# A change to a kernel

A Trainium2 kernel in Tile for eight cores. Each change is traced through the code before it is run; then its result is given, and at the end why.

## The inputs

From the reference program:

~~~python
kernel_name = 'mk_seq_preln_d1_jaxref_r4_3fe075'
~~~

The reference program's inputs, by name, type and shape, before any split over the cores:

~~~text
L0_attn_inputs: bfloat16 [16, 512, 256]
L0_attn_W_qkv: bfloat16 [256, 4096]
L0_attn_W_out: bfloat16 [2048, 256]
L0_ffn_U1: bfloat16 [256, 64]
L0_ffn_V1: bfloat16 [64, 1024]
L0_ffn_b1: bfloat16 [1024]
L0_ffn_U2: bfloat16 [1024, 64]
L0_ffn_V2: bfloat16 [64, 256]
L0_ffn_b2: bfloat16 [256]
~~~

## The kernel

This version passes the check below.

~~~python
import math
import numpy as np
import concourse.bass as bass
import concourse.tile as tile
from concourse import mybir
from concourse.libnrt import PhysicalAddress
from concourse.replica_groups import get_dma_mask_from_physical, logical_to_physical_core_id
FP = mybir.dt.float32
BF = mybir.dt.bfloat16
ACT = mybir.ActivationFunctionType
ALU = mybir.AluOpType
NB, S, D = 2, 512, 256
NH, NKV, HD = 32, 16, 64
NG = 8
EPS = 1e-5
def input_shard_spec():
    return {"L0_attn_inputs": (("core_a", "core_b", "hbm"), None, None)}
def _slopes():
    base = 2.0 ** (-(2.0 ** (-(math.log2(NH) - 3))))
    return (base ** np.arange(1, NH + 1, dtype=np.float32)).astype(np.float32)
def kernel(tc: tile.TileContext, ins: dict, outs: list) -> None:
    nc = tc.nc
    x_in = ins["L0_attn_inputs"]
    wqkv = ins["L0_attn_W_qkv"]
    wout = ins["L0_attn_W_out"]
    out = outs[0]
    slopes = _slopes()
    p = np.arange(128, dtype=np.float32)
    bias_np = np.zeros((128, NH * 4), np.float32)
    for h in range(NH):
        for d in range(4):
            bias_np[:, h * 4 + d] = slopes[h] * (p - 56.0 - 128.0 * d)
    bias_dr = nc.inline_tensor(bias_np, name="alibi_bias_tab")
    cst_dr = nc.inline_tensor(np.eye(128, dtype=np.float32), name="const_tab")
    from contextlib import ExitStack
    with ExitStack() as es:
        cpool = es.enter_context(tc.tile_pool(name="cpool", bufs=1))
        wpool = es.enter_context(tc.tile_pool(name="wpool", bufs=1))
        qkpool = es.enter_context(tc.tile_pool(name="qkpool", bufs=3))
        apool = es.enter_context(tc.tile_pool(name="apool", bufs=1))
        spool = es.enter_context(tc.tile_pool(name="spool", bufs=2))
        ppool = es.enter_context(tc.tile_pool(name="ppool", bufs=4))
        fpool = es.enter_context(tc.tile_pool(name="fpool", bufs=2))
        ps_sc = es.enter_context(tc.tile_pool(name="ps_sc", bufs=2, space=bass.MemoryType.PSUM))
        ps_r = es.enter_context(tc.tile_pool(name="ps_r", bufs=4, space=bass.MemoryType.PSUM))
        x_sb = cpool.tile([128, 8, D], BF, name="x_sb")
        for b in range(2):
            eng = (nc.sync, nc.scalar)[b]
            eng.dma_start(out=x_sb[:, b * 4 : b * 4 + 4, :], in_=x_in[b, :, :].rearrange("(t p) d -> p t d", p=128))
        ident = cpool.tile([128, 128], BF, name="ident")
        nc.gpsimd.dma_start(out=ident[:], in_=cst_dr[:, :])
        btab = cpool.tile([128, NH * 4], FP, name="btab")
        nc.gpsimd.dma_start(out=btab[:], in_=bias_dr[:, :])
        nhalf = cpool.tile([128, 8], FP, name="nhalf")
        nc.gpsimd.memset(nhalf[:], -0.5)
        wq = wpool.tile([128, 4, 2048], BF, name="wq", offset=0)
        wk = wpool.tile([128, 4, 1024], BF, name="wk", offset=16384)
        wv = wpool.tile([128, 4, 1024], BF, name="wv", offset=24576)
        def load_w(dst, n0, n1, c0, eng):
            for half in range(2):
                eng.dma_start(
                    out=dst[64 * half : 64 * half + 64, :, n0:n1],
                    in_=wqkv[:, c0 + n0 : c0 + n1].rearrange("(c p) n -> p c n", p=64),
                )
        load_w(wk, 0, 256, 2048, nc.scalar)
        load_w(wq, 0, 256, 0, nc.sync)
        load_w(wv, 0, 256, 3072, nc.scalar)
        load_w(wq, 256, 2048, 0, nc.sync)
        load_w(wk, 256, 1024, 2048, nc.sync)
        load_w(wv, 256, 1024, 3072, nc.sync)
        wo = cpool.tile([128, 24, D], BF, name="wo")
        for half in range(2):
            nc.sync.dma_start(
                out=wo[64 * half : 64 * half + 64, :, :], in_=wout[0 : 24 * HD, :].rearrange("(h p) n -> p h n", p=64)
            )
        wo2 = cpool.tile([128, 2, 2, D], BF, name="wo2")
        for gg in range(2):
            for s in range(2):
                r0 = (24 + 4 * gg + 2 * s) * HD
                nc.sync.dma_start(
                    out=wo2[64 * s : 64 * s + 64, gg, :, :], in_=wout[r0 : r0 + 2 * HD, :].rearrange("(r p) n -> p r n", p=64)
                )
        u1 = cpool.tile([128, 2, 64], BF, name="u1")
        nc.sync.dma_start(out=u1[:], in_=ins["L0_ffn_U1"][:, :].rearrange("(k p) r -> p k r", p=128))
        v1 = cpool.tile([65, 1024], BF, name="v1")
        nc.sync.dma_start(out=v1[0:64, :], in_=ins["L0_ffn_V1"][:, :])
        nc.sync.dma_start(out=v1[64:65, :], in_=ins["L0_ffn_b1"][:].rearrange("(o n) -> o n", o=1))
        u2 = cpool.tile([128, 8, 64], BF, name="u2")
        nc.sync.dma_start(out=u2[:], in_=ins["L0_ffn_U2"][:, :].rearrange("(f p) r -> p f r", p=128))
        v2 = cpool.tile([65, D], BF, name="v2")
        nc.sync.dma_start(out=v2[0:64, :], in_=ins["L0_ffn_V2"][:, :])
        nc.sync.dma_start(out=v2[64:65, :], in_=ins["L0_ffn_b2"][:].rearrange("(o n) -> o n", o=1))
        def ln_stats(src, ntile, tag):
            mv = spool.tile([128, ntile, 2], FP, name="mv_" + tag)
            for i in range(ntile):
                st = spool.tile([128, 6], FP, name="st_" + tag)
                nc.vector.bn_stats(out=st[:], in_=src(i))
                nc.vector.bn_aggr(out=mv[:, i, :], in_=st[:])
            rs = spool.tile([128, ntile], FP, name="rs_" + tag)
            ve = spool.tile([128, ntile], FP, name="ve_" + tag)
            nc.vector.tensor_scalar(out=ve[:], in0=mv[:, :, 1], scalar1=EPS, scalar2=None, op0=ALU.add)
            nc.gpsimd.tensor_tensor(out=rs[:], in0=ve[:], in1=nhalf[:, 0:ntile], op=ALU.pow)
            return mv, rs
        def ln_apply(src, ntile, dst, mv, rs):
            for i in range(ntile):
                nc.vector.tensor_scalar(
                    out=dst(i), in0=src(i), scalar1=mv[:, i, 0:1], scalar2=rs[:, i : i + 1],
                    op0=ALU.subtract, op1=ALU.mult,
                )
        def ln(src, ntile, dst, tag):
            ln_apply(src, ntile, dst, *ln_stats(src, ntile, tag))
        xn = cpool.tile([128, 8, D], BF, name="xn")
        xnT = cpool.tile([128, 4, S], BF, name="xnT")
        pt1 = [ps_r.tile([128, 2, S], BF, name="pt%d" % i, tag="rot") for i in range(2)]
        for b in range(2):
            ln(lambda i: x_sb[:, b * 4 + i, :], 4, lambda i: xn[:, b * 4 + i, :], "ln1")
            lo, hi = 64 * b, 64 * b + 64
            for t in range(4):
                for c in range(4):
                    nc.tensor.transpose(
                        out=pt1[c // 2][lo:hi, c % 2, t * 128 : (t + 1) * 128],
                        in_=xn[:, b * 4 + t, c * 64 : c * 64 + 64], identity=ident,
                    )
        nc.vector.tensor_copy(out=xnT[:, 0:2, :], in_=pt1[0][:])
        nc.scalar.copy(out=xnT[:, 2:4, :], in_=pt1[1][:])
        qk, vt, wg = {}, {}, {}
        def reorder(g, lo_eng, hi_eng):
            t = qkpool.tile([128, 4, 3, 2, 64], BF, name="wg", tag="wg", bufs=2)
            wg[g] = t
            kv = wk[64:128, :, g * 128 : (g + 1) * 128].rearrange("p c (s n) -> p c s n", n=64)
            for s in range(2):
                hi_eng(out=t[64:128, :, 2, s, :], in_=kv[:, :, 1 - s, :])
            for s in range(2):
                w = wq[:, :, g * 256 + s * 128 : g * 256 + s * 128 + 128].rearrange("p c (r n) -> p c r n", n=64)
                lo_eng(out=t[0:64, :, 0:2, s, :], in_=w[0:64])
                hi_eng(out=t[64:128, :, 0:2, 1 - s, :], in_=w[64:128])
        def proj_qk(g, r):
            if g not in qk:
                qk[g] = qkpool.tile([128, 3, 2, S], BF, name="qk", tag="qk")
            pb = [ps_r.tile([128, S], FP, name="pqk%d" % i, tag="rot") for i in range(2)]
            def step(c0, c1):
                for c in range(c0, c1):
                    for hf in range(2):
                        lo, hi = 64 * hf, 64 * hf + 64
                        if r == 2 and hf == 0:
                            w = wk[lo:hi, c, g * 128 : (g + 1) * 128]
                        else:
                            w = wg[g][lo:hi, c, r, :, :].rearrange("p s n -> p (s n)")
                        nc.tensor.matmul(pb[hf][:], lhsT=w, rhs=xnT[lo:hi, c, :], start=(c == 0), stop=(c == 3))
            step(0, 2)
            yield
            step(2, 4)
            for hf in range(2):
                eng = nc.scalar.copy if g == 0 and hf == 1 and r != 1 else nc.vector.tensor_copy
                eng(out=qk[g][:, r, hf, :], in_=pb[hf][:])
            yield
        def proj_v(g):
            vt[g] = qkpool.tile([128, 2, 4, 2, 65], BF, name="vt", tag="vt", bufs=4)
            nc.gpsimd.memset(vt[g][:, :, :, :, 64:65], 1.0)
            pb = [ps_r.tile([128, 4, 128], FP, name="pv%d" % i, tag="rot") for i in range(2)]
            def step(t0, t1):
                for t in range(t0, t1):
                    for c in range(4):
                        for hf in range(2):
                            lo, hi = 64 * hf, 64 * hf + 64
                            nc.tensor.matmul(
                                pb[hf][:, t, :], lhsT=xnT[lo:hi, c, t * 128 : (t + 1) * 128],
                                rhs=wv[lo:hi, c, g * 128 : (g + 1) * 128], start=(c == 0), stop=(c == 3),
                            )
            step(0, 2)
            yield
            step(2, 4)
            for hf in range(2):
                nc.vector.tensor_copy(
                    out=vt[g][:, hf, :, :, 0:64], in_=pb[hf][:].rearrange("p t (a n) -> p t a n", n=64)
                )
            yield
        def proj(g):
            yield from proj_qk(g, 2)
            yield from proj_qk(g, 0)
            yield from proj_qk(g, 1)
            yield from proj_v(g)
        def layout(i0, i1):
            spans, idx, o = {}, {}, 0
            for d in range(4):
                js = [j for j in range(4) if i0 <= j + d < i1]
                spans[d] = (o, js)
                for j in js:
                    idx[(j, j + d)] = o
                    o += 1
            return spans, idx
        PIECES = {"full": (0, 4, ((0,), (1,), (2, 3))), "lo": (0, 2, ((0, 1),)), "hi": (2, 4, ((0, 2), (1, 3)))}
        def scores(pt, spec, piece):
            i0, i1, tiles = PIECES[piece]
            spans, _ = layout(i0, i1)
            same = spec[0][3] == spec[1][3]
            for dl in tiles:
                sc = ps_sc.tile([128, 2, S], FP, name="sc", tag="sc")
                off = 0
                parts = []
                for d in dl:
                    o, js = spans[d]
                    for k, j in enumerate(js):
                        for hf in range(2):
                            lo, hi = 64 * hf, 64 * hf + 64
                            g, r, sl, h = spec[hf]
                            nc.tensor.matmul(
                                sc[:, hf, off + k * 128 : off + (k + 1) * 128],
                                lhsT=qk[g][lo:hi, 2, sl, j * 128 : (j + 1) * 128],
                                rhs=qk[g][lo:hi, r, sl, (j + d) * 128 : (j + d + 1) * 128],
                                start=True, stop=True,
                            )
                    parts.append((d, off, o, len(js)))
                    off += len(js) * 128
                for d, po, o, n in parts:
                    for hs in ((slice(0, 2),) if same else (slice(0, 1), slice(1, 2))):
                        h = spec[hs.start][3]
                        nc.scalar.activation(
                            out=pt[:, hs, o : o + n, :],
                            in_=sc[:, hs, po : po + n * 128].rearrange("p s (j q) -> p s j q", q=128),
                            func=ACT.Exp, bias=btab[:, h * 4 + d : h * 4 + d + 1], scale=0.125,
                        )
                    if d == 0:
                        nc.gpsimd.affine_select(
                            out=pt[:, :, o : o + n, :], in_=pt[:, :, o : o + n, :], pattern=[[0, 2], [0, n], [1, 128]],
                            compare_op=ALU.is_ge, fill=0.0, base=0, channel_multiplier=-1,
                        )
                yield
        rl = cpool.tile([128, NH, 2, 4], FP, name="rl")
        def av(pt, s, g, hh, b, odst, piece):
            a = hh // 2
            h = 4 * g + hh
            i0, i1, _ = PIECES[piece]
            ni = i1 - i0
            _, idx = layout(i0, i1)
            u = ps_r.tile([128, ni, 65], FP, name="u", tag="rot")
            for i in range(i0, i1):
                for j in range(i + 1):
                    nc.tensor.matmul(
                        u[:, i - i0, :], lhsT=pt[:, s, idx[(j, i)], :], rhs=vt[g][:, b, j, a, :],
                        start=(j == 0), stop=(j == i),
                    )
            nc.vector.reciprocal(out=rl[:, h, b, i0:i1], in_=u[:, :, 64])
            nc.vector.tensor_tensor(
                out=odst, in0=u[:, :, 0:64], in1=rl[:, h, b, i0:i1].unsqueeze(2).broadcast_to([128, ni, 64]), op=ALU.mult
            )
        att = apool.tile([128, 24, S], BF, name="att")
        att2 = apool.tile([128, 2, 4, S], BF, name="att2")
        yacc = cpool.tile([128, 8, D], FP, name="yacc")
        def outproj_main(tp, k):
            i0 = [b * 4 + 2 * tp for b in range(2)]
            pb = [ps_r.tile([128, 2, D], FP, name="po%d" % i, tag="rot") for i in range(2)]
            for kk, h0, h1 in ((0, 0, 8), (0, 8, 16), (0, 16, 24), (1, 0, 8), (1, 8, 16), (1, 16, 24)):
                t = 2 * tp + kk
                for h in range(h0, h1):
                    for b in range(2):
                        lo, hi = 64 * b, 64 * b + 64
                        nc.tensor.matmul(
                            pb[b][:, kk, :], lhsT=att[lo:hi, h, t * 128 : (t + 1) * 128], rhs=wo[lo:hi, h, :],
                            start=(h == 0), stop=(h == 23),
                        )
                if (kk, h0) != (1, 16):
                    yield
            for b in range(2):
                nc.vector.tensor_tensor(
                    out=yacc[:, i0[b] : i0[b] + 2, :], in0=pb[b][:], in1=x_sb[:, i0[b] : i0[b] + 2, :], op=ALU.add
                )
            yield
        def run(gen, n=1):
            for _ in range(n):
                if next(gen, "end") == "end":
                    return
        def chain(gens):
            for x in gens:
                yield from x
        reorder(0, nc.gpsimd.tensor_copy, nc.scalar.copy)
        run(proj_qk(0, 2), 100)
        run(proj_qk(0, 0), 100)
        reorder(1, nc.gpsimd.tensor_copy, nc.gpsimd.tensor_copy)
        fills = chain([proj_qk(0, 1), proj_v(0)] + [proj(g) for g in range(1, NG)])
        nfill = 4 + 8 * (NG - 1)
        done = 0
        pts = {}
        osb = {}
        def av_main(n):
            g, hh = n // 4, n % 4
            if hh == 0:
                osb[g] = spool.tile([128, 4, 4, 2, 64], BF, name="osb", tag="osb")
            for b in range(2):
                av(pts[n], b ^ (hh // 2), g, hh, b, osb[g][:, hh, :, b, :], "full")
            last = g == 5
            if hh == 3 and not last or hh == 1 and last:
                nh = hh + 1
                nc.sync.dma_start_transpose(
                    out=att[:, 4 * g : 4 * g + nh, :].rearrange("p h (i q) -> p (h i) q", q=128),
                    in_=osb[g][:, 0:nh].rearrange("p h i b d -> p (h i b d)"),
                )
            elif hh >= 2 and last:
                pt = ps_r.tile([128, S], BF, name="ptm", tag="rot")
                for i in range(4):
                    nc.tensor.transpose(
                        out=pt[:, i * 128 : (i + 1) * 128], in_=osb[g][:, hh, i, :, :].rearrange("p b d -> p (b d)"), identity=ident
                    )
                nc.vector.tensor_copy(out=att[:, n, :], in_=pt[:])
        for n in range(24):
            g, hh = n // 4, n % 4
            if hh == 0 and g + 2 < NG:
                reorder(g + 2, nc.gpsimd.tensor_copy, nc.gpsimd.tensor_copy)
            a, r = hh // 2, hh % 2
            pts[n] = ppool.tile([128, 2, 10, 128], BF, name="P", tag="P")
            sc = scores(pts[n], [(g, r, a ^ hf, n) for hf in range(2)], "full")
            for k in range(2):
                run(sc)
                want = -(-(2 * n + k + 1) * nfill // 48)
                run(fills, want - done)
                done = want
            run(sc, 2)
            if n > 0:
                av_main(n - 1)
        TOK = {0: (0, 0, 4), 1: (1, 0, 2), 2: (1, 2, 4)}
        NAME = {0: "full", 1: "lo", 2: "hi"}
        def scores_tail(pc, q):
            b = TOK[pc][0]
            gg, r = q // 2, q % 2
            pts[(pc, q)] = ppool.tile([128, 2, 10, 128], BF, name="P", tag="P")
            return scores(
                pts[(pc, q)], [(6 + gg, r, b, 24 + 4 * gg + 2 * (hf ^ b) + r) for hf in range(2)], NAME[pc]
            )
        def av_tail(pc, q):
            b, i0, i1 = TOK[pc]
            ni = i1 - i0
            gg, r = q // 2, q % 2
            o2 = spool.tile([128, ni, 2, 64], BF, name="o2", tag="o2_%d" % ni, bufs=3)
            for s in range(2):
                av(pts[(pc, q)], s ^ b, 6 + gg, 2 * s + r, b, o2[:, :, s, :], NAME[pc])
            dst = att2[:, b, q, i0 * 128 : i1 * 128]
            if q < 3:
                nc.sync.dma_start_transpose(
                    out=dst.rearrange("p (i q) -> p i q", q=128), in_=o2[:].rearrange("p i s d -> p (i s d)")
                )
            else:
                pt = ps_r.tile([128, ni * 128], BF, name="pto", tag="rot")
                for i in range(ni):
                    nc.tensor.transpose(
                        out=pt[:, i * 128 : (i + 1) * 128], in_=o2[:, i, :, :].rearrange("p s d -> p (s d)"), identity=ident
                    )
                nc.vector.tensor_copy(out=dst, in_=pt[:])
        ysb = [fpool.tile([128, TOK[pc][2] - TOK[pc][1], D], BF, name="ysb%d" % pc, bufs=1) for pc in range(3)]
        pTs = {}
        def tail_a(pc):
            b, t0, t1 = TOK[pc]
            nt = t1 - t0
            xn2 = fpool.tile([128, nt, D], BF, name="xn2", tag="xn2_%d" % nt)
            stats = []
            for tp in range(nt // 2):
                po = ps_r.tile([128, 2, D], FP, name="po", tag="rot")
                i0 = b * 4 + t0 + 2 * tp
                for kk in range(2):
                    t = t0 + 2 * tp + kk
                    for q in range(4):
                        nc.tensor.matmul(
                            po[:, kk, :], lhsT=att2[:, b, q, t * 128 : (t + 1) * 128], rhs=wo2[:, q // 2, q % 2, :],
                            start=(q == 0), stop=(q == 3),
                        )
                for kk in range(2):
                    nc.vector.tensor_tensor(
                        out=yacc[:, i0 + kk, :], in0=po[:, kk, :], in1=yacc[:, i0 + kk, :], op=ALU.add
                    )
                stats.append(ln_stats(lambda i: yacc[:, i0 + i, :], 2, "ln2"))
                yield
            for tp in range(nt // 2):
                i0 = b * 4 + t0 + 2 * tp
                ln_apply(lambda i: yacc[:, i0 + i, :], 2, lambda i: xn2[:, 2 * tp + i, :], *stats[tp])
            yield
            xT = fpool.tile([128, 2, nt * 128], BF, name="xT", tag="xT%d" % nt)
            pt = ps_r.tile([128, 2, nt, 128], BF, name="pt2", tag="rot")
            for i in range(nt):
                for k in range(2):
                    nc.tensor.transpose(out=pt[:, k, i, :], in_=xn2[:, i, k * 128 : (k + 1) * 128], identity=ident)
            nc.vector.tensor_copy(out=xT[:], in_=pt[:].rearrange("p k i q -> p k (i q)"))
            yield
            pp = ps_r.tile([64, nt * 128], FP, name="pp", tag="rot")
            for k in range(2):
                nc.tensor.matmul(pp[:], lhsT=u1[:, k, :], rhs=xT[:, k, :], start=(k == 0), stop=(k == 1))
            nc.vector.tensor_copy(out=pTs[pc][0:64, :], in_=pp[:])
            yield
        for pc in range(3):
            nt = TOK[pc][2] - TOK[pc][1]
            pTs[pc] = fpool.tile([65, nt * 128], BF, name="pT%d" % pc, bufs=1)
            nc.gpsimd.memset(pTs[pc][64:65, :], 1.0)
        qTs = {}
        for pc in range(3):
            nt = TOK[pc][2] - TOK[pc][1]
            qTs[pc] = fpool.tile([65, nt * 128], BF, name="qT%d" % pc, bufs=1)
            nc.gpsimd.memset(qTs[pc][64:65, :], 1.0)
        def tail_b(pc):
            b, t0, t1 = TOK[pc]
            n = (t1 - t0) * 128
            nf = 1024 // n
            hT = fpool.tile([128, 8, n], BF, name="hT", tag="hT%d" % n, bufs=512 // n)
            qp = None
            for fp in range(8 // nf + 1):
                if fp < 8 // nf:
                    hp = ps_sc.tile([128, nf, n], FP, name="hp", tag="sc")
                    for q in range(nf):
                        f = nf * fp + q
                        nc.tensor.matmul(
                            hp[:, q, :], lhsT=v1[:, f * 128 : (f + 1) * 128], rhs=pTs[pc][:], start=True, stop=True
                        )
                    nc.scalar.activation(out=hT[:, nf * fp : nf * fp + nf, :], in_=hp[:], func=ACT.Gelu_apprx_tanh)
                    yield
                if fp > 0:
                    if qp is None:
                        qp = ps_r.tile([64, n], FP, name="qp", tag="rot")
                    for f in range(nf * (fp - 1), nf * fp):
                        nc.tensor.matmul(qp[:], lhsT=u2[:, f, :], rhs=hT[:, f, :], start=(f == 0), stop=(f == 7))
                    if fp == 8 // nf:
                        nc.vector.tensor_copy(out=qTs[pc][0:64, :], in_=qp[:])
                    yield
            for tp in range((t1 - t0) // 2):
                yp = ps_r.tile([128, 2, D], FP, name="yp", tag="rot")
                for k in range(2):
                    i = 2 * tp + k
                    nc.tensor.matmul(yp[:, k, :], lhsT=qTs[pc][:, i * 128 : (i + 1) * 128], rhs=v2[:], start=True, stop=True)
                i0 = b * 4 + t0 + 2 * tp
                nc.vector.tensor_tensor(
                    out=ysb[pc][:, 2 * tp : 2 * tp + 2, :], in0=yp[:], in1=yacc[:, i0 : i0 + 2, :], op=ALU.add
                )
            yield
        om = chain(outproj_main(tp, 0) for tp in range(2))
        a0, a1, a2 = (tail_a(pc) for pc in range(3))
        b0, b1, b2 = (tail_b(pc) for pc in range(3))
        plan = {
            (0, 0): ((om,), (om,), ()), (0, 1): ((), (om,), ()), (0, 2): ((om,), (om,), ()), (0, 3): ((om,), (om,), (om,)),
            (1, 0): ((om,), ()), (1, 1): ((om,), ()), (1, 2): ((om,), (a0,)), (1, 3): ((om,), (a0,)),
            (2, 0): ((), (a0,), (a0,)), (2, 1): ((a0, a1), (b0,), (b0, b0, b0)), (2, 2): ((a1,), (b0, b0, b0, a1), (b0, b0)),
            (2, 3): ((), (a1, b0), (b0,)),
        }
        prev = None
        for pc in range(3):
            for q in range(4):
                sc = scores_tail(pc, q)
                groups = plan[(pc, q)]
                for grp in groups[:-1]:
                    run(sc)
                    for x in grp:
                        run(x)
                run(sc, 4)
                if prev is None:
                    av_main(23)
                else:
                    av_tail(*prev)
                for x in groups[-1]:
                    run(x)
                prev = (pc, q)
        av_tail(2, 3)
        for x in (b1, a2, b1, b1, a2, b1, a2, b1, a2, b2, b2, b2, b2, b2):
            run(x)
        for x in (om, a0, a1, a2, b0, b1, b2):
            run(x, 100)
        land = [
            wpool.tile([128, 8, TOK[pc][2] - TOK[pc][1], D], BF, name="land%d" % pc, offset=o * 16384 // 2)
            for pc, o in ((0, 0), (1, 2), (2, 3))
        ]
        with tc.collective(replica_groups=[list(range(8))], shared_outs=[x[:] for x in land], sems=3) as cc:
            for arm in tc.SwitchCoreId([mybir.EngineType.Pool, mybir.EngineType.SP], n=128):
                rank = arm.logical % 8
                root_phys = logical_to_physical_core_id(arm.logical - rank, arm.node_id_4)
                if rank == 0:
                    total = 0
                    cc.wait_entry_barrier(synchronizes=[x[:] for x in land])
                    for r in range(1, 8):
                        sp = logical_to_physical_core_id(arm.logical + r, arm.node_id_4)
                        total += bin(get_dma_mask_from_physical(sp, root_phys)).count("1")
                    for pc in range(3):
                        b, t0, t1 = TOK[pc]
                        def dst(r):
                            return out[2 * r + b, t0 * 128 : t1 * 128, :].rearrange("(t p) d -> p t d", p=128)
                        nc.sync.dma_start(out=dst(0), in_=ysb[pc][:])
                        cc.wait_inc(cc.sems[pc], total, acquire=[land[pc][:]])
                        for r in range(1, 8):
                            nc.sync.dma_start(out=dst(r), in_=land[pc][:, r])
                else:
                    pa = PhysicalAddress.from_phys(root_phys, node_id=arm.node_id_4)
                    for pc in range(3):
                        cc.remote_dma(
                            land[pc][:, rank].rearrange("p t d -> p (t d)"), ysb[pc][:].rearrange("p t d -> p (t d)"),
                            remote_sem=cc.sems[pc], pid=pa.pnc, routing_id=pa.rid,
                            dma_engine_mask=get_dma_mask_from_physical(arm.pa.phys, root_phys),
                        )
~~~

## The check

Each version is built for the chip and then run in the instruction-level simulator with its race detector on. The run must end, and the outputs must be finite and agree with the reference within bounds. A version can fail by a data race, a semaphore race, a deadlock, NaN or inf, wrong values, a read of memory that it has not written, or a refusal by the build. The simulator fills memory that was never written with NaN and refuses most reads of bytes that still belong to an earlier tile. Tile gives a tile its slot at its first write; tiles of one tag take their slots in the order in which the code first writes them, while other ready work may be reordered; a deadlock over slots is found when the kernel is built. The race detector takes semaphore waits and drains, with what follows from them, as order. Queue order serves between TensorE's matmuls and transposes, except in the row-tile case below; on another engine it does not order a compute instruction's write after an earlier compute instruction's read, whatever the distance. It also counts as data races, when nothing orders them, two engines on one PSUM bank and 32-partition quadrant, reads included; two matmuls from different row tiles of one tiling mode into one bank and quadrant; and two Pool instructions in which different Q7 cores both read or both write the same 16 partitions, the cores being counted from each operand's start partition. A wait on an engine's compute instruction covers its earlier compute instructions. Most reads of SBUF or PSUM bytes last written under another tensor's name are refused, padding included.

## Change 1, to the kernel above

~~~diff
--- before.py
+++ after.py
@@ -101,14 +101,14 @@
             nc.vector.tensor_scalar(out=ve[:], in0=mv[:, :, 1], scalar1=EPS, scalar2=None, op0=ALU.add)
             nc.gpsimd.tensor_tensor(out=rs[:], in0=ve[:], in1=nhalf[:, 0:ntile], op=ALU.pow)
             return mv, rs
-        def ln_apply(src, ntile, dst, mv, rs):
+        def ln_apply(src, ntile, dst, mv, rs, eng):
             for i in range(ntile):
-                nc.vector.tensor_scalar(
+                eng.tensor_scalar(
                     out=dst(i), in0=src(i), scalar1=mv[:, i, 0:1], scalar2=rs[:, i : i + 1],
                     op0=ALU.subtract, op1=ALU.mult,
                 )
         def ln(src, ntile, dst, tag):
-            ln_apply(src, ntile, dst, *ln_stats(src, ntile, tag))
+            ln_apply(src, ntile, dst, *ln_stats(src, ntile, tag), nc.vector)
         xn = cpool.tile([128, 8, D], BF, name="xn")
         xnT = cpool.tile([128, 4, S], BF, name="xnT")
         pt1 = [ps_r.tile([128, 2, S], BF, name="pt%d" % i, tag="rot") for i in range(2)]
@@ -370,7 +370,7 @@
                 yield
             for tp in range(nt // 2):
                 i0 = b * 4 + t0 + 2 * tp
-                ln_apply(lambda i: yacc[:, i0 + i, :], 2, lambda i: xn2[:, 2 * tp + i, :], *stats[tp])
+                ln_apply(lambda i: yacc[:, i0 + i, :], 2, lambda i: xn2[:, 2 * tp + i, :], *stats[tp], nc.gpsimd)
             yield
             xT = fpool.tile([128, 2, nt * 128], BF, name="xT", tag="xT%d" % nt)
             pt = ps_r.tile([128, 2, nt, 128], BF, name="pt2", tag="rot")
@@ -432,10 +432,12 @@
         b0, b1, b2 = (tail_b(pc) for pc in range(3))
         plan = {
             (0, 0): ((om,), (om,), ()), (0, 1): ((), (om,), ()), (0, 2): ((om,), (om,), ()), (0, 3): ((om,), (om,), (om,)),
-            (1, 0): ((om,), ()), (1, 1): ((om,), ()), (1, 2): ((om,), (a0,)), (1, 3): ((om,), (a0,)),
-            (2, 0): ((), (a0,), (a0,)), (2, 1): ((a0, a1), (b0,), (b0, b0, b0)), (2, 2): ((a1,), (b0, b0, b0, a1), (b0, b0)),
-            (2, 3): ((), (a1, b0), (b0,)),
+            (1, 0): ((om,), ()), (1, 1): ((om,), ()), (1, 2): ((om,), (a0, a0)), (1, 3): ((om,), (a0, a0)),
+            (2, 0): ((a0,), (a0,), ()), (2, 1): ((a1,), (a1,), (a1,)), (2, 2): ((), (b0, b0, b0, b0), (b0, b0, a1)),
+            (2, 3): ((), (b0, b0), (b0,)),
         }
+        plan[(1, 2)] = ((om,), (a0,))
+        plan[(1, 3)] = ((om,), (a0,))
         prev = None
         for pc in range(3):
             for q in range(4):
@@ -453,22 +455,38 @@
                 for x in groups[-1]:
                     run(x)
                 prev = (pc, q)
-        av_tail(2, 3)
-        for x in (b1, a2, b1, b1, a2, b1, a2, b1, a2, b2, b2, b2, b2, b2):
-            run(x)
-        for x in (om, a0, a1, a2, b0, b1, b2):
+        run(b0, 100)
+        for x in (om, a0):
             run(x, 100)
         land = [
             wpool.tile([128, 8, TOK[pc][2] - TOK[pc][1], D], BF, name="land%d" % pc, offset=o * 16384 // 2)
             for pc, o in ((0, 0), (1, 2), (2, 3))
         ]
         with tc.collective(replica_groups=[list(range(8))], shared_outs=[x[:] for x in land], sems=3) as cc:
+            def send(arm, rank, root_phys, pc):
+                pa = PhysicalAddress.from_phys(root_phys, node_id=arm.node_id_4)
+                cc.remote_dma(
+                    land[pc][:, rank].rearrange("p t d -> p (t d)"), ysb[pc][:].rearrange("p t d -> p (t d)"),
+                    remote_sem=cc.sems[pc], pid=pa.pnc, routing_id=pa.rid,
+                    dma_engine_mask=get_dma_mask_from_physical(arm.pa.phys, root_phys),
+                )
+            for arm in tc.SwitchCoreId([mybir.EngineType.Pool], n=128):
+                rank = arm.logical % 8
+                root_phys = logical_to_physical_core_id(arm.logical - rank, arm.node_id_4)
+                if rank == 0:
+                    cc.wait_entry_barrier(synchronizes=[])
+                else:
+                    send(arm, rank, root_phys, 0)
+            av_tail(2, 3)
+            for x in (a2, b1, b1, b1, b1, a2, b1, a2, a2, b2, b2, b2, b2, b2):
+                run(x)
+            for x in (a1, a2, b1, b2):
+                run(x, 100)
             for arm in tc.SwitchCoreId([mybir.EngineType.Pool, mybir.EngineType.SP], n=128):
                 rank = arm.logical % 8
                 root_phys = logical_to_physical_core_id(arm.logical - rank, arm.node_id_4)
                 if rank == 0:
                     total = 0
-                    cc.wait_entry_barrier(synchronizes=[x[:] for x in land])
                     for r in range(1, 8):
                         sp = logical_to_physical_core_id(arm.logical + r, arm.node_id_4)
                         total += bin(get_dma_mask_from_physical(sp, root_phys)).count("1")
@@ -481,10 +499,5 @@
                         for r in range(1, 8):
                             nc.sync.dma_start(out=dst(r), in_=land[pc][:, r])
                 else:
-                    pa = PhysicalAddress.from_phys(root_phys, node_id=arm.node_id_4)
-                    for pc in range(3):
-                        cc.remote_dma(
-                            land[pc][:, rank].rearrange("p t d -> p (t d)"), ysb[pc][:].rearrange("p t d -> p (t d)"),
-                            remote_sem=cc.sems[pc], pid=pa.pnc, routing_id=pa.rid,
-                            dma_engine_mask=get_dma_mask_from_physical(arm.pa.phys, root_phys),
-                        )
+                    for pc in range(1, 3):
+                        send(arm, rank, root_phys, pc)
~~~

### Trace

**Step 1. The diff, in order.**
- `ln_apply` gains `eng`. The ln1 call passes `nc.vector`, and `tail_a` passes `nc.gpsimd`, which touches `yacc`, `mv`, `rs` and `xn2`.
- The `plan` rows for pc 1 and 2 are rewritten, moving steps of a0, a1 and b0. Two lines after the dict overwrite `plan[(1, 2)]` and `plan[(1, 3)]`.
- After the score loop, `run(b0, 100)` and then om and a0 are drained. `av_tail(2, 3)` and the remaining a2, b1, b2 steps move inside the collective.
- A `send` helper and a first Pool-only switch appear. Rank 0 calls `cc.wait_entry_barrier(synchronizes=[])` there, and the others send pc 0.
- The old barrier over `land` is removed. The last switch sends only pc 1 and 2.

**Step 2. Is LayerNorm apply legal on Pool?** The operands are `yacc` (fp32, SBUF), `mv[:, i, 0:1]` and `rs[:, i : i + 1]` (fp32 columns, SBUF), and the output is `xn2` (bf16, SBUF). No PSUM operand is present, which matters because the Trainium skill's PSUM page bars GpSimd from PSUM. All operands start at partition 0, so each Q7 core stays on its own 16 partitions. `rs` is produced on Pool by the `pow` and `mv` on Vector, and both dependencies run through tiles that Tile tracks. This hunk closes.

**Step 3. How many steps does each generator hold?**
- `tail_a(0)`: nt = 4. The `po` loop yields twice, then one yield follows `ln_apply`, one follows the `xT` copy, and one follows `nc.vector.tensor_copy(out=pTs[pc][0:64, :], in_=pp[:])`. That is 5 steps, and the `pTs` write sits in step 5.
- `tail_a(1)`: nt = 2, so 1 + 1 + 1 + 1 = 4 steps, with the `pTs` write in step 4.
- `tail_b(0)`: n = 512, nf = 2. fp 0 yields once, fp 1, 2 and 3 twice each, fp 4 once, and the `yp` part once: 9 steps. Step 1 already reads `rhs=pTs[pc][:]`.
- `outproj_main`: 6 steps per tp, 12 in all.

**Step 4. Are the inputs of a0's first steps ready?** om runs 2, 1, 2 and 3 steps over (0,0) to (0,3), for 8. It then runs once in each of (1,0), (1,1), (1,2) and (1,3), reaching 12. a0 step 1 in (1,2) needs `yacc` rows 0 and 1, written at om step 6. a0 step 2 in (1,3) needs rows 2 and 3, written at om step 12, in an earlier group of the same iteration. `att2[:, 0, 3]` is written by `av_tail(0, 3)`, called in iteration (1,0). Those inputs are ready.

**Step 5. Are the inputs of a1's first step ready?** a1 starts in (2,1). It reads `att2[:, 1, q]` for tokens 0 to 255. `av_tail(1, 3)` is called in iteration (2,0), so these exist. a1 runs 3 steps in (2,1) and 1 in (2,2), which makes 4, so `pTs[1]` is filled before b1 begins after the loop.

**Step 6. Has a0 reached step 5 before b0 reads `pTs[0]`?** The dict literal gives `(a0, a0)` in (1,2) and in (1,3), plus two in (2,0): 6 calls, enough for 5 steps. The next two lines replace those rows:

`plan[(1, 2)] = ((om,), (a0,))`
`plan[(1, 3)] = ((om,), (a0,))`

The loop therefore runs:
- (1,2): a0 step 1.
- (1,3): a0 step 2.
- (2,0), `((a0,), (a0,), ())`: a0 step 3 (`ln_apply`) and step 4 (transposes into `xT`).
- (2,1), `((a1,), (a1,), (a1,))`: no a0.
- (2,2), `((), (b0, b0, b0, b0), (b0, b0, a1))`: b0 starts, still with no a0.
- (2,3): `(b0, b0)` and `(b0,)`.

a0 stands at 4 of 5 when b0 begins. The rows before the change gave 1 + 1 + 2 + 1 = 5, the last of them in the first group of (2,1), just ahead of b0.

**Step 7. Does anything else fill `pTs[0]` rows 0 to 63?** The only other writer is `nc.gpsimd.memset(pTs[pc][64:65, :], 1.0)`, which covers row 64. The tile is `[65, 512]` under its own name `pT0` with `bufs=1`, so no earlier tile of its tag supplied data. The missing copy comes from `for x in (om, a0): run(x, 100)`, placed after `run(b0, 100)`.

By then b0 has taken 4 + 2 + 2 + 1 = 9 steps, its whole body. The first b0 matmul, with `lhsT=v1[:, 0:128]` and `rhs=pTs[0][:]`, contracts over 65 partitions, of which 64 are unwritten. Program order sets the tracked dependencies, so the late copy becomes a write after this read. It cannot move ahead of it. The read is of bytes that nothing wrote, on every core and every schedule.

**Step 8. What follows from the read?** The unwritten bytes hold NaN, so `hp`, `hT`, `qTs[0]` and `ysb[0]` would become NaN if the run carried on. The cause met first is the read itself.

**Step 9. Does the empty barrier list free `land` too early?** `land0` covers 16384 bytes at offset 0, the bytes of `wq`. `land1` (8192 at 16384) covers `wk`, and `land2` (8192 at 24576) covers `wv`. With `synchronizes=[]` the call names none of them.

On rank 0 the Pool code before the switch includes a0's `ln_apply`. Its data come from `yacc`, hence from `att2`, hence from `vt[7]` and `qk[7]`, whose PE projections waited on the `wg` copies that read `wq` and `wk`. That chain, together with PE queue order, puts the weight reads as printed ahead of a0's `ln_apply` on Pool. The builder's handling of an empty list is not printed, so this stays a possible fault only.

**Step 10. The remaining sends.** `send(arm, rank, root_phys, 0)` reads `ysb[0]`, written by b0's last step. The pc 1 and 2 sends follow the final drain of b1 and b2. `total` and the three semaphores are unchanged.

**Step 11. Weighing.** The certain fault is the b0 matmul on `pTs[0][0:64]` before a0's fifth step. The barrier question is only possible, and it comes later. The forecast is a read of memory that was never written. NaN is the other name the same event could take.

Verdict before the run: it reads memory that it has not written, or goes out of bounds (chance of passing: 3 in 100).

### Result

The version read memory that it had not written, or went out of bounds.

~~~text
concourse.bass_interp.WorkerFailure: Worker process crashed during simulation: 1 (exit code 1), 2 (exit code 1), 3 (exit code 1), 4 (exit code 1), 5 (exit code 1), 6 (exit code 1), 7 (exit code 1), 8 (exit code 1)
Worker 1 raised RuntimeError: Attempt to read data for sbuf tensor pT0_2218 (id: 96) accessed memory that's partially uninitialized
(The other workers' errors are in this exception's `raised`, and on stderr.)
~~~

## Trying a fix

Steps 6 and 7 found this fault. The message's `pT0_2218` is `pTs[0]`, and "partially uninitialized" fits its rows 0 to 63 beside the memset row 64. The `plan[(1, 3)]` override takes away the missing fifth a0 call. The `plan[(1, 2)]` override must stay: om reaches step 12 only in (1, 3).

~~~diff
--- before.py
+++ after.py
@@ -438,5 +438,4 @@
         }
         plan[(1, 2)] = ((om,), (a0,))
-        plan[(1, 3)] = ((om,), (a0,))
         prev = None
         for pc in range(3):
~~~

a0 now takes 1 step in (1, 2), 2 in (1, 3) after om's twelfth step, and 2 in (2, 0): five, so `pTs[0]` is filled before b0 starts in (2, 2). Statistics tiles stay within their two slots. The chief risk is a fault hidden so far: `synchronizes=[]` may leave arrivals in `land` unordered against the weight reads. That risk keeps the chance moderate. Chance of passing: 62 in 100.

The patched version passed the check.

The run confirms that a fifth a0 call before b0 is enough for the check; the patched version was not run on a chip. The patch cures the fault and gives up only one override line, so a0's third step moves to (1, 3). The empty last group of (2, 0) could have taken the fifth call instead. The pass shows no fault from `synchronizes=[]`, but no run tested that hunk alone, so it is not proven.

## Why change 1 failed

A tracked dependency follows the order in which the code is traced. The copy into `pTs[0]`, traced after b0's matmuls, is therefore a write after their reads and cannot supply them. The rule comes from the code and the message. Before the change these reads were protected by a0's fifth call, in the first group of (2, 1). A chip would be harmed: the matmul would contract 64 rows of unrelated bytes into `hp`, and from there they would reach `ysb[0]` (not run).

The trace in hindsight. Step 6 decided it: it applied the two overriding lines before it counted. Step 7 closed it by finding no other writer that comes in time. Step 8's spread of NaN was not run, since the simulator refused the read. Step 9 rested on unprinted builder behaviour for `synchronizes=[]`; that call also stands in the patched version, so the check accepts it there, which settles nothing about the chip. The Pool `ln_apply` of step 2 passes there too.

To carry over. When a hand-written plan of generator steps is rewritten, count each producer's calls after every later override of the table, and see that, before the consumer's first step that reads its data, they reach the step that writes them; here that was a0's last step.
